# A change to a kernel

A Trainium2 kernel in raw Bass. Each change is traced through the code before it is run; then its result is given, and at the end why.

## The inputs

The reference program's inputs, by name, type and shape:

~~~text
L0_attn_hidden_states: float32 [1, 1024, 512]
L0_attn_Wq_a: float32 [512, 192]
L0_attn_q_a_ln_w: float32 [192]
L0_attn_Wq_b: float32 [192, 6144]
L0_attn_Wkv_a: float32 [512, 128]
L0_attn_kv_a_ln_w: float32 [64]
L0_attn_Wkv_b: float32 [64, 8192]
L0_attn_Wo: float32 [4096, 512]
L0_ffn_gate_w: float32 [1792, 512]
L0_ffn_gate_su: float32 [1792, 4]
L0_ffn_gate_sv: float32 [4, 512]
L0_ffn_up_w: float32 [1792, 512]
L0_ffn_up_su: float32 [1792, 4]
L0_ffn_up_sv: float32 [4, 512]
L0_ffn_down_w: float32 [512, 1792]
L0_ffn_down_su: float32 [512, 4]
L0_ffn_down_sv: float32 [4, 1792]
L1_attn_attn_qkvw: float32 [512, 1536]
L1_attn_attn_qkvb: float32 [1536]
L1_attn_attn_ow: float32 [512, 512]
L1_attn_attn_ob: float32 [512]
L1_ffn_qweight: int32 [512, 512]
L1_ffn_scales: float32 [8192, 1]
L1_ffn_zeros: float32 [8192, 1]
L1_ffn_bias: float32 [512]
~~~

## The kernel

This version passes the check below. Parts that the changes do not touch are left out, as marked.

~~~python
import concourse.bass as bass
from concourse import mybir
from contextlib import ExitStack
F32 = mybir.dt.float32
F32R = mybir.dt.float32r
BF16 = mybir.dt.bfloat16
I32 = mybir.dt.int32
ALU = mybir.AluOpType
ACT = mybir.ActivationFunctionType
AX = mybir.AxisListType
P = 128
S = 1024
D = 512
NT = S // P
ND = D // P
BANK = 512
NHALF = S // BANK
# ... lines 18 to 30 left out
HD = 16
GROUPS = H // 4
MHA_SCALE = float(HD ** -0.5)
QGROUP = 32
def wait(engine, semaphore, value):
    if isinstance(value, int) and value <= 0:
        return
    engine.wait_ge(semaphore, value)
class Semaphores:
    def __init__(self, nc, name):
        self.nc, self.name, self.taken = nc, name, []
    def __call__(self, name):
        self.taken.append(self.nc.alloc_semaphore(name=f"{self.name}_{name}"))
# ... lines 44 to 47 left out
def norm_block(nc, name, x, hT, ident, project=None, out_dram=None, x_dram=None, scalar_work=None, vector_work=None,
               sync_work=None, projected=None, sync_first=None, sync_each=None, pool_work=None):
    with ExitStack() as ctx:
        sem = lambda n: ctx.enter_context(nc.semaphore(f"{name}_{n}"))
        sb = lambda n, s, d=F32: ctx.enter_context(nc.sbuf_tensor(f"{name}_{n}", s, d))
# ... lines 53 to 64 left out
        py = [ctx.enter_context(nc.psum_tensor(f"{name}_py{i}", [P, D], F32)) for i in range(2)]
# ... lines 66 to 73 left out
        if x_dram is not None:
            @block.sync
            def _(sp):
                for n, (first, end) in enumerate(x_tiles):
                    sp.dma_start(x[:, first:end, :], x_dram[first * P:end * P, :].rearrange("(t p) d -> p t d", p=P)
                                 ).then_inc(x_in[n], 16)
        @block.tensor
        def _(pe):
# ... lines 82 to 96 left out
        def _(act):
# ... lines 98 to 114 left out
        def _(dve):
# ... lines 116 to 130 left out
            def take_x(t):
                if x_dram is not None:
                    dve.wait_ge(x_in[sum(t >= end for _, end in x_tiles)], 16)
# ... lines 134 to 181 left out
        if out_dram is not None:
            @block.sync
            def _(sp):
# ... lines 185 to 197 left out
        if pool_work is not None:
            @block.gpsimd
            def _(pool):
                pool_work(pool)
def front(nc, io, ident, m, x, h, pe_scratch, rows_scratch):
    sem = Semaphores(nc, "fr")
    with ExitStack() as ctx:
        sb = lambda n, s, d=F32: ctx.enter_context(nc.sbuf_tensor(f"fr_{n}", s, d))
        NCH = H * ROPE // BANK
        HPC = BANK // ROPE
# ... lines 208 to 211 left out
        WCUT = 8
# ... lines 213 to 247 left out
        half = QR - P
        @block.sync
        def _(sp):
            rows = io["x"].rearrange("(t p) d -> p t d", p=P)
            sp.dma_start(x[:, 0:1, :], rows[:, 0:1, :]).then_inc(x_in[0], 16)
            sp.dma_start(ident[:], io["ident"]).then_inc(ident_in, 16)
            sp.dma_start(x[:, 1:2, :], rows[:, 1:2, :]).then_inc(x_in[1], 16)
            sp.dma_start(w_a[:], io["w_a"]).then_inc(w_a_in, 16)
            for t in range(2, NT, 2):
                sp.dma_start(x[:, t:t + 2, :], rows[:, t:t + 2, :]).then_inc(x_in[1 + t // 2], 16)
# ... lines 258 to 273 left out
        def _(pe):
# ... lines 275 to 298 left out
            def rotary(n):
# ... lines 300 to 307 left out
                tokens, cols = tile_of(t), slice(c * BANK, (c + 1) * BANK)
                for k, (q, weights) in enumerate((
                        (m["q1_hi"][:, tokens], w_pe_hi[:, 0, cols]), (m["q1_hi"][:, tokens], w_pe_lo[:, 0, cols]),
                        (m["q1_lo"][:, tokens], w_pe_hi[:, 0, cols]), (m["q2"][:, tokens], w_pe_hi[:, 1, cols]),
                        (m["q2"][:, tokens], w_pe_lo[:, 1, cols]))):
# ... lines 313 to 338 left out
        def _(act):
# ... lines 340 to 370 left out
            def upper_w(n):
# ... lines 372 to 374 left out
                cols = slice(n % (WCUT // 2) * cut, (n % (WCUT // 2) + 1) * cut)
                nc.scalar.copy(w_pe_hi[:, a, cols], w_pe[:, a, cols]).then_inc(w_hi_ready, 1)
# ... lines 377 to 405 left out
        def _(dve):
# ... lines 407 to 422 left out
            def norm_parts(b):
# ... lines 424 to 436 left out
                for t in range(b * BATCH, (b + 1) * BATCH):
                    latent = raw[:, t, QR:QR + CR].unsqueeze(1).to_broadcast([P, 2, CR])
# ... lines 439 to 452 left out
            def rotate(n):
# ... lines 454 to 456 left out
                heads = lambda ap: ap.rearrange("p (h r) -> p h r", h=HPC)
                table = lambda tab: tab[:, t, :].unsqueeze(1).to_broadcast([P, HPC, ROPE])
                nc.vector.tensor_tensor(heads(rope_a[:, n % 2, :]), heads(pq[n % 4][:]), table(cos), ALU.mult)
                nc.vector.tensor_tensor(heads(rope_b[:, n % 2, :]), heads(pq[n % 4][:]), table(sin), ALU.mult
# ... lines 461 to 484 left out
        def _(pool):
            nc.gpsimd.memset(w_pe_lo[half:P, 1, :].bitcast(F32), 0.0).then_inc(pool_done, 1)
            pool.wait_ge(pool_done, 1)
            for n in range(WCUT):
                a, cut = n // (WCUT // 2), H * ROPE // (WCUT // 2)
                rows = slice(0, P if a == 0 else half)
                cols = slice(n % (WCUT // 2) * cut, (n % (WCUT // 2) + 1) * cut)
                pool.wait_ge(w_hi_ready, n + 1)
                nc.gpsimd.tensor_tensor(w_pe_lo[rows, a, cols], w_pe[rows, a, cols], w_pe_hi[rows, a, cols].bitcast(F32),
# ... lines 494 to 504 left out
def mla_heads(nc, io, ident, m, h, pe_scratch, r_scratch, a_scratch):
    sem = Semaphores(nc, "mh")
    with ExitStack() as ctx:
# ... lines 508 to 523 left out
        spread = sb("spread", [P, BANK])
# ... lines 525 to 537 left out
        inverse_ready, row_out, spread_in = sem("inverse_ready"), sem("row_out"), sem("spread_in")
# ... lines 539 to 567 left out
        def _(sp):
# ... lines 569 to 575 left out
            def spread_rows(i, half):
# ... lines 577 to 581 left out
                for e in range(2):
                    row = r_scratch[i, half, 4 * e:4 * e + 4, :].rearrange("t q -> (t q)").unsqueeze(0)
                    sp.dma_start(spread[e * CR:(e + 1) * CR, :], row.to_broadcast([CR, BANK])).then_inc(spread_in, 16)
# ... lines 585 to 613 left out
        def _(pe):
# ... lines 615 to 636 left out
            def prep_rows(i, half):
                pe.wait_ge(prep_used, row_no(i, half))
                pe.wait_ge(inverse_ready, 2 * i + half + 1)
# ... lines 640 to 679 left out
            def mix_high(i, first, end):
                if first == 0:
# ... lines 682 to 684 left out
                for j in range(first, end):
# ... lines 686 to 726 left out
        def _(act):
# ... lines 728 to 733 left out
            def take_queries(i, half):
                act.wait_ge(prep_ready, queries_no(i, half) + 1)
                for e in range(2):
                    rows = rows_of(e)[0]
                    last = nc.scalar.copy(q_hi[rows, i % 2, e, half_of(half)], prep_ps[rows, :])
                last.then_inc(q_hi_ready, 1)
            def take_rotary(i, e):
                act.wait_ge(pe_in, 16 * (i + 1))
                rows = rows_of(e)[1]
                nc.scalar.copy(q_hi[rows, i % 2, e, :], pe32[rows, :]).then_inc(pe_hi_ready, 1)
# ... lines 744 to 799 left out
        def _(dve):
            nc.vector.tensor_copy(mask[:], m["mask"][:]).then_inc(consts, 1)
            nc.vector.tensor_copy(ident_bf[:], ident[:]).then_inc(consts, 1)
            def lower_absorbed(i):
                dve.wait_ge(absorbed_ready, i + 1)
                for a, rows in enumerate((slice(0, P), TAIL)):
                    last = nc.vector.tensor_tensor(absorbed_lo[rows, a, :], prep_ps[rows, a * P:(a + 1) * P],
                                                   absorbed_hi[rows, a, :].bitcast(F32), ALU.subtract)
# ... lines 808 to 812 left out
            def lower_queries(i, half):
                dve.wait_ge(q_hi_ready, 2 * i + half + 1)
                for e in range(2):
                    rows = rows_of(e)[0]
                    place = (rows, i % 2, e, half_of(half))
                    last = nc.vector.tensor_tensor(q_lo[place], prep_ps[rows, :], q_hi[place].bitcast(F32), ALU.subtract)
# ... lines 819 to 836 left out
            def invert(i, half):
# ... lines 838 to 840 left out
                nc.vector.reciprocal(inverse[:, half, :], sums[:, i % 2, half, :]).then_inc(inverse_ready, 1)
            def take_mix(i, half):
                n = 2 * i + half
                dve.wait_ge(mix_ready, n + 1)
                dve.wait_ge(spread_in, 32 * (n + 1))
                wait(dve, mixed_out, 16 * n)
                nc.vector.tensor_tensor(mixed[:], mix_ps[:], spread[:], ALU.mult).then_inc(mix_taken, 1)
# ... lines 848 to 883 left out
        def _(pool):
            nc.gpsimd.memset(absorbed_lo[QR - P:P, 1, :].bitcast(F32), 0.0).then_inc(zeroed, 1)
            for i in range(PAIRS):
                pool.wait_ge(pe_hi_ready, 2 * (i + 1))
                for half in range(2):
                    for e in range(2):
                        rows = rows_of(e)[1]
                        place = (rows, i % 2, e, half_of(half))
                        nc.gpsimd.tensor_tensor(q_lo[place], pe32[rows, half_of(half)], q_hi[place].bitcast(F32), ALU.subtract
# ... lines 893 to 901 left out
def mla_output(nc, io, ident, m, h, sides, w_in, work, a_scratch, x_dram_out):
    with ExitStack() as ctx:
        sem = lambda n: ctx.enter_context(nc.semaphore(f"mo_{n}"))
# ... lines 905 to 930 left out
        def sync_first(sp):
            sp.wait_ge(sides_split, 2)
            for cols, out, parts in ((slice(0, LEFT), slice(0, RIGHT), (sides_hi, sides_hi, sides_lo)),
                                     (slice(LEFT, LEFT + DOWN), slice(RIGHT, SIDES), (sides_hi, sides_lo, sides_hi))):
                for n, part in enumerate(parts):
                    sp.dma_start(sides[RANK * n:RANK * (n + 1), out].bitcast(F32), part[:, cols]).then_inc(sides_out, 16)
# ... lines 937 to 953 left out
def ffn_inner(nc, io, h, sides, w_in, work, d, down_hi, down_lo):
    with ExitStack() as ctx:
        sem = lambda s: ctx.enter_context(nc.semaphore(f"ff_{s}"))
# ... lines 957 to 972 left out
        def _(sp):
# ... lines 974 to 977 left out
        def _(pe):
# ... lines 979 to 987 left out
            def products(it):
                pe.wait_ge(split, it + 1)
                for half in range(NHALF):
                    wait(pe, d_ready, 2 * it + half - 1)
                    for n, (out, ready) in enumerate(((gate_ps, gate_ready), (up_ps, up_ready))):
                        for k in range(ND):
                            cols = slice(n * D + k * P, n * D + (k + 1) * P)
                            for m, (weights, h) in enumerate(((w_hi, hT_hi), (w_hi, hT_lo), (w_lo, hT_hi))):
                                final = nc.tensor.matmul(out[half][:], weights[:, it % 2, cols], h[:, k, half_of(half)],
                                                         start=k == 0 and m == 0, stop=k == ND - 1 and m == 2)
                        final.then_inc(ready, 1)
# ... lines 999 to 1004 left out
        def _(act):
# ... lines 1006 to 1021 left out
        def _(dve):
# ... lines 1023 to 1047 left out
def mha_inputs(nc, io, h, spare, w_hi, w_lo, hi, lo, scratch):
    with ExitStack() as ctx:
        sem = lambda s: ctx.enter_context(nc.semaphore(f"ai_{s}"))
# ... lines 1051 to 1057 left out
        w_hi_ready, w_ready, ready, full_ready, hi_ready, lo_ready = (sem(s) for s in (
            "w_hi_ready", "w_ready", "ready", "full_ready", "hi_ready", "lo_ready"))
        part_out, v_ready, v_out = [sem(f"part_out{i}") for i in range(3)], sem("v_ready"), [sem(f"v_out{i}") for i in range(2)]
        block = ctx.enter_context(nc.Block())
        NQK = 2 * ND * NHALF
        of = lambda part, c: part[:, ND * c:ND * (c + 1), :]
        @block.sync
        def _(sp):
# ... lines 1066 to 1068 left out
                    for dst, src in ((bias_qk[:], io["bias_qk"]), (bias_v[:], io["bias_v"])):
                        sp.dma_start(dst, src).then_inc(bias_in, 16)
            for n in range(NQK):
                blk, half = divmod(n, NHALF)
                for part, buf, done in ((0, hi, hi_ready), (1, lo, lo_ready)):
                    sp.wait_ge(done, n + 1)
                    sp.dma_start(scratch["qk"][part, blk * P:(blk + 1) * P, half * BANK:(half + 1) * BANK],
                                 buf[:, n % 3, :].bitcast(F32)
                                 ).then_inc(part_out[n % 3], 16)
            for t in range(NT):
                sp.wait_ge(v_ready, t + 1)
                sp.dma_start(scratch["v"][t * P:(t + 1) * P, :], values[t % 2].rearrange("p h r -> p (h r)")
                             ).then_inc(v_out[t % 2], 16)
            for i in range(3):
                sp.wait_ge(part_out[i], 32 * len(range(i, NQK, 3)))
            for i in range(2):
                sp.wait_ge(v_out[i], 16 * NT // 2)
        @block.tensor
        def _(pe):
            for n in range(NQK + NT):
                wait(pe, full_ready, min(n - 3, NQK))
                wait(pe, v_ready, n - 3 - NQK)
                blk, half = divmod(n, NHALF)
                c = blk // ND if n < NQK else 2
                pe.wait_ge(w_ready, c + 1)
                for k in range(ND):
                    for m, (a, b) in enumerate(((0, 0), (0, 1), (1, 0))):
                        weights = of((w_hi, w_lo)[a], c)
                        if n < NQK:
                            left, right = weights[:, k, blk % ND * P:(blk % ND + 1) * P], h[b][:, k, half * BANK:(half + 1) * BANK]
                        else:
                            left, right = h[b][:, k, (n - NQK) * P:(n - NQK + 1) * P], weights[:, k, :]
                        last = nc.tensor.matmul(ps[n % 4][:], left, right, start=k == 0 and m == 0, stop=k == ND - 1 and m == 2)
                last.then_inc(ready, 1)
        @block.scalar
        def _(act):
            def upper(c):
                act.wait_ge(w_in[c], 16)
                nc.scalar.copy(of(w_hi, c), w[c]).then_inc(w_hi_ready, 1)
            upper(0)
            act.wait_ge(bias_in, 32)
            for n in range(NQK):
                blk = n // NHALF
                if n in (1, 3):
                    upper((n + 1) // 2)
                act.wait_ge(ready, n + 1)
                wait(act, lo_ready, n - 2)
                nc.scalar.activation(full[:, n % 3, :], ps[n % 4][:], ACT.Identity, bias=bias_qk[:, blk:blk + 1]
                                     ).then_inc(full_ready, 1)
        @block.vector
        def _(dve):
            def lower(c):
                dve.wait_ge(w_hi_ready, c + 1)
                nc.vector.tensor_tensor(of(w_lo, c), w[c], of(w_hi, c).bitcast(F32), ALU.subtract).then_inc(w_ready, 1)
            for v in values:
                nc.vector.memset(v[:, :, HD:2 * HD], 1.0)
            lower(0)
            for n in range(NQK):
                if n in (1, 3):
                    lower((n + 1) // 2)
                dve.wait_ge(full_ready, n + 1)
                if n >= 3:
                    dve.wait_ge(part_out[n % 3], 32 * (n // 3))
                nc.vector.tensor_copy(hi[:, n % 3, :], full[:, n % 3, :]).then_inc(hi_ready, 1)
                dve.wait_ge(hi_ready, n + 1)
                nc.vector.tensor_tensor(lo[:, n % 3, :], full[:, n % 3, :], hi[:, n % 3, :].bitcast(F32), ALU.subtract
                                        ).then_inc(lo_ready, 1)
            dve.wait_ge(bias_in, 32)
            for t in range(NT):
                dve.wait_ge(ready, NQK + t + 1)
                if t >= 2:
                    dve.wait_ge(v_out[t % 2], 16 * (t // 2))
                nc.vector.tensor_tensor(values[t % 2][:, :, 0:HD], ps[(NQK + t) % 4][:].rearrange("p (h r) -> p h r", h=H),
                                        bias_v[:].rearrange("p (h r) -> p h r", h=H), ALU.add).then_inc(v_ready, 1)
class Shares:
    def __init__(self, nc, layer, scratch):
        sem = lambda n: layer.enter_context(nc.semaphore(f"as_{n}"))
        sb = lambda n, s, d=F32: layer.enter_context(nc.sbuf_tensor(f"as_{n}", s, d))
        self.nc, self.inverse_rows = nc, scratch["inverse_mha"]
        self.hi, self.lo = sb("c_hi", [P, ND, S], F32R), sb("c_lo", [P, ND, S], F32R)
# ... lines 1149 to 1156 stand in the diff
        return slice(64 * (g % 2), 64 * (g % 2) + 64), slice(half * BANK, (half + 1) * BANK)
# ... lines 1158 to 1170 stand in the diff
        dve.wait_ge(self.sums_in[half], 16 * (g + 1))
        wait(dve, self.inverse_out[half], 16 * g)
        self.nc.vector.reciprocal(self.inverse[half][:], self.sums[half][:]).then_inc(self.inverse_ready, 1)
    def spread_inverse(self, sp, g, half):
        rows, cols = self.place(g, half)
        sp.wait_ge(self.inverse_ready, NHALF * g + half + 1)
        sp.dma_start(self.inverse_rows[g, half], self.inverse[half][:]).then_inc(self.inverse_out[half], 16)
# ... lines 1178 to 1189 stand in the diff
        self.nc.gpsimd.tensor_copy(self.hi[rows, k, cols], self.c[rows, cols]).then_inc(self.hi_ready, 1)
        pool.wait_ge(self.hi_ready, b + 1)
        self.nc.gpsimd.tensor_tensor(self.lo[rows, k, cols], self.c[rows, cols], self.hi[rows, k, cols].bitcast(F32), ALU.subtract
                                     ).then_inc(self.ready, 1)
        pool.wait_ge(self.ready, b + 1)
def mha_heads(nc, io, scratch, later, shares):
    with ExitStack() as ctx:
        sem = lambda s: ctx.enter_context(nc.semaphore(f"ah_{s}"))
        sb = lambda n, s, dt=F32: ctx.enter_context(nc.sbuf_tensor(f"ah_{n}", s, dt))
        PARTS = 3 * HD
        DEPTH = 3
        NUNIT = NHALF * NT
        UNITS = GROUPS * NUNIT
        HALF_MAX = 4 * NT
        NMAX = NHALF * HALF_MAX
# ... lines 1205 to 1211 stand in the diff
        v = [sb(f"v{i}", [P, NT, 4 * 2 * HD]) for i in range(DEPTH)]
        out = sb("out", [P, 2, S])
        raw, codes = sb("raw", [P, D]), sb("codes", [P, D], I32)
        zeros, scales = sb("zeros", [P, D]), sb("scales", [P, D])
        bias_f, bias_hi, bias_lo = (sb(n, [P, 2 * D // P]) for n in ("bias_f", "bias_hi_part", "bias_lo_part"))
        minus_half = sb("minus_half", [P, TOTAL])
        minus_max = [sb(f"minus_max{i}", [P, 32]) for i in range(NHALF)]
        rows = [sb(f"rows{i}", [32, P]) for i in range(NHALF)]
        probs = sb("probs", [P, 4, 2 * BANK])
        ring = ctx.enter_context(nc.psum_tensor("ah_ring", [P, 3, BANK], F32))
        score_ps = [ctx.enter_context(nc.psum_tensor(f"ah_score{i}", [P, 2, BANK], F32)) for i in range(2)]
        mix_ps = ctx.enter_context(nc.psum_tensor("ah_mix", [P, BANK], F32))
        later_in, weights_in, pool_done = sem("later_in"), sem("weights_in"), sem("pool_done")
        bias_split, weights_used, bias_in = sem("bias_split"), sem("weights_used"), sem("bias_in")
        stacks_in = [sem(f"stacks_in{i}") for i in range(DEPTH)]
        v_in = [sem(f"v_in{i}") for i in range(DEPTH)]
        rows_in = [sem(f"rows_in{i}") for i in range(NHALF)]
        max_ready, max_taken, cleared, max_joined, rows_ready = (sem(s) for s in (
            "max_ready", "max_taken", "cleared", "max_joined", "rows_ready"))
        scores_ready, probs_ready, mixed, out_taken = (sem(s) for s in ("scores_ready", "probs_ready", "mixed", "out_taken"))
        block = ctx.enter_context(nc.Block())
        qk_rows = scratch["qk"].rearrange("part (kind g p c d) s -> part kind g p d c s", kind=2, g=GROUPS, p=2, c=2)
        v_rows = scratch["v"].rearrange("(t p) n -> p t n", p=P)
# ... lines 1235 to 1241 stand in the diff
        def _(sp):
            def load(g):
                a = g % DEPTH
                wait(sp, scores_ready, 2 * NUNIT * (g - DEPTH + 1))
                for p in range(2):
                    for kind, stack, parts in ((0, q_stack[a], (0, 0, 1)), (1, k_stack[a], (0, 1, 0))):
                        for n, part in enumerate(parts):
                            sp.dma_start(stack[64 * p + n * HD:64 * p + (n + 1) * HD, :, :].bitcast(F32),
                                         qk_rows[part, kind, g, p]).then_inc(stacks_in[a], 16)
                wait(sp, mixed, NUNIT * (g - DEPTH + 1))
                sp.dma_start(v[a][:], v_rows[:, :, 4 * g * 2 * HD:4 * (g + 1) * 2 * HD]).then_inc(v_in[a], 16)
            def put_ones(a):
                for p in range(2):
                    row = 64 * p + PARTS
                    sp.dma_start(k_stack[a][row:row + 1, :, :].bitcast(F32), rows_01[1:2, 0:2]).then_inc(stacks_in[a], 16)
            def put_max(g, half):
                sp.wait_ge(rows_ready, NHALF * g + half + 1)
                for head in range(4):
                    p, c = divmod(head, 2)
                    row = 64 * p + PARTS
                    sp.dma_start(q_stack[g % DEPTH][row:row + 1, c, half * BANK:(half + 1) * BANK].bitcast(F32),
                                 rows[half][4 * head:4 * head + 4, :]).then_inc(rows_in[half], 16)
            def load_weights(k):
                wait(sp, weights_used, k)
                sp.dma_start(raw[:], io["o_w"][:, k, :]).then_inc(weights_in, 16)
                sp.dma_start(codes[:], io["qweight"][k * P:(k + 1) * P, :]).then_inc(weights_in, 16)
                for dst, src in ((zeros, io["zeros"]), (scales, io["scales"])):
                    rows = src[k * P // QGROUP:(k + 1) * P // QGROUP, :].unsqueeze(1)
                    sp.dma_start(dst[:], rows.to_broadcast([P // QGROUP, QGROUP, D])).then_inc(weights_in, 16)
            def put_bias():
                sp.wait_ge(bias_split, 2)
                for n, part in enumerate((bias_hi, bias_lo)):
                    sp.dma_start(later["bias"][n:n + 1, :, :].bitcast(F32), part[:]).then_inc(bias_in, 16)
            for g in range(2):
                put_ones(g)
                load(g)
            put_max(0, 0)
            put_ones(2)
            load(2)
            put_max(0, 1)
            sp.dma_start(bias_f[:], io["biases"]).then_inc(later_in, 16)
            shares.put(sp, 0, 0, out, out_taken)
            put_max(1, 0)
            shares.spread_inverse(sp, 0, 0)
            for g in range(1, GROUPS):
                shares.put(sp, g - 1, 1, out, out_taken)
                put_max(g, 1)
                shares.spread_inverse(sp, g - 1, 1)
                if DEPTH <= g + 2 < GROUPS:
                    load(g + 2)
                if g <= ND:
                    load_weights(g - 1)
                if g == ND + 1:
                    put_bias()
                shares.put(sp, g, 0, out, out_taken)
                if g + 1 < GROUPS:
                    put_max(g + 1, 0)
                shares.spread_inverse(sp, g, 0)
            shares.put(sp, GROUPS - 1, 1, out, out_taken)
            sp.wait_ge(bias_in, 32)
        @block.gpsimd
        def _(pool):
            n = [0]
            def then(instruction):
                n[0] += 1
                instruction.then_inc(pool_done, 1)
                pool.wait_ge(pool_done, n[0])
            nc.gpsimd.memset(later["ones"][:].bitcast(F32), 1.0)
            pool.wait_ge(later_in, 16)
            nc.gpsimd.tensor_copy(bias_hi[:].bitcast(F32R), bias_f[:]).then_inc(bias_split, 1)
            pool.wait_ge(bias_split, 1)
            nc.gpsimd.tensor_tensor(bias_lo[:].bitcast(F32R), bias_f[:], bias_hi[:], ALU.subtract).then_inc(bias_split, 1)
            pool.wait_ge(bias_split, 2)
            def split_weights(k):
                pool.wait_ge(weights_in, 64 * (k + 1))
                then(nc.gpsimd.tensor_copy(later["w_out"][0][:, k, :], raw[:]))
                then(nc.gpsimd.tensor_tensor(later["w_out"][1][:, k, :], raw[:], later["w_out"][0][:, k, :].bitcast(F32),
                                             ALU.subtract))
                then(nc.gpsimd.tensor_copy(raw[:], codes[:]))
                then(nc.gpsimd.tensor_tensor(raw[:], raw[:], zeros[:], ALU.subtract))
# ... lines 1322 to 1333 left out
        def _(pe):
# ... lines 1335 to 1345 left out
            def scores(g, u, c):
# ... lines 1347 to 1351 left out
                for p in range(2):
                    rows = stack_rows(p, PARTS + 1)
                    last = nc.tensor.matmul(score_ps[c][:, p, :], k_stack[a][rows, c, j * P:(j + 1) * P],
                                            q_stack[a][rows, c, half * BANK:(half + 1) * BANK], start=True, stop=True)
                last.then_inc(scores_ready, 1)
            def mix(g, u):
                a = g % DEPTH
                half, j = divmod(u, NT)
                if u == 0:
                    wait(pe, v_in[a], 16 * (g // DEPTH + 1))
                if j == 0:
                    wait(pe, out_taken, NHALF * g + half)
                wait(pe, probs_ready, 2 * (NUNIT * g + u + 1))
                for head in range(4):
                    p, c = divmod(head, 2)
                    rows = slice(32 * head, 32 * head + 32)
                    last = nc.tensor.matmul(mix_ps[rows, :], v[a][:, j, rows], probs[:, 2 * (u % 2) + c, p * BANK:(p + 1) * BANK],
                                            start=j == 0, stop=j == NT - 1)
                last.then_inc(mixed, 1)
            done = 0
            for n in range(UNITS + 1):
                for stage in range(3):
                    while done < maxima_before(n, stage):
                        one_maximum(done)
                        done += 1
                    if n < UNITS and stage < 2:
                        scores(n // NUNIT, n % NUNIT, stage)
                    if n and stage == 2:
                        mix((n - 1) // NUNIT, (n - 1) % NUNIT)
        @block.scalar
        def _(act):
            def take_out(g, half):
                wait(act, mixed, NUNIT * g + NT * (half + 1))
                shares.free_out(act, g, half)
                nc.scalar.copy(out[:, g % 2, half * BANK:(half + 1) * BANK], mix_ps[:]).then_inc(out_taken, 1)
            def exp(g, u, c):
                wait(act, scores_ready, 2 * (NUNIT * g + u) + c + 1)
                wait(act, mixed, NUNIT * g + u - 1)
                nc.scalar.activation(probs[:, 2 * (u % 2) + c, :], score_ps[c][:].rearrange("p e n -> p (e n)"),
                                     ACT.Exp, scale=MHA_SCALE).then_inc(probs_ready, 1)
            for g in range(GROUPS):
                for u in range(NUNIT):
                    exp(g, u, 0)
                    exp(g, u, 1)
                    if u == 0 and g:
                        take_out(g - 1, 1)
                    if u == NT:
                        take_out(g, 0)
            take_out(GROUPS - 1, 1)
        @block.vector
        def _(dve):
            def take_one(m):
                dve.wait_ge(max_ready, m + 1)
                nc.vector.reduce_max(minus_half[:, m:m + 1], ring[:, m % 3, :], AX.X, negate=True).then_inc(max_taken, 1)
            def join(b):
                half = b % NHALF
                if b < NHALF:
                    dve.wait_ge(cleared, NHALF)
                dve.wait_ge(max_taken, HALF_MAX * (b + 1))
                wait(dve, rows_ready, b - 1)
                halves = minus_half[:, HALF_MAX * b:HALF_MAX * (b + 1)].rearrange("q (t c two p) -> q t c two p", c=2, two=2, p=2)
                nc.vector.tensor_tensor(minus_max[half][:, 0:16].rearrange("q (p c t) -> q t c p", p=2, c=2),
                                        halves[:, :, :, 0, :], halves[:, :, :, 1, :], ALU.min).then_inc(max_joined, 1)
            def turn(b):
                half = b % NHALF
                dve.wait_ge(max_joined, b + 1)
                wait(dve, rows_in[half], 16 * 4 * (b // NHALF))
                for k in range(4):
                    quarter = slice(32 * k, 32 * k + 32)
                    last = nc.vector.transpose(rows[half][:, quarter], minus_max[half][quarter, :])
                last.then_inc(rows_ready, 1)
            for half in range(NHALF):
                nc.vector.memset(minus_max[half][:], 0.0).then_inc(cleared, 1)
            m, joined, turned, inverted = 0, 0, 0, 0
            while m < TOTAL:
                take_one(m)
                m += 1
                if turned < joined:
                    turn(turned)
                    turned += 1
# ... lines 1432 to 1438 stand in the diff
                if b >= joined:
                    join(b)
                turn(b)
            for b in range(inverted, NHALF * GROUPS - 1):
                shares.invert(dve, b)
def mha_tail(nc, ident, x, later, shares, out_dram):
    with ExitStack() as ctx:
        sem = lambda n: ctx.enter_context(nc.semaphore(f"at_{n}"))
        sb = lambda n, s, d=F32: ctx.enter_context(nc.sbuf_tensor(f"at_{n}", s, d))
        eps = sb("eps", [P, 1])
        stats, mv = sb("stats", [P, 2, 6]), sb("mv", [P, 3, NT, 2])
        std, rstd, shift = (sb(n, [P, 3, NT]) for n in ("std", "rstd", "shift"))
        yn, zn, hn = sb("yn", [P, 2, D]), sb("zn", [P, 2, D]), sb("hn", [P, 2, D])
        hT_hi, hT_lo = sb("hT_hi", [P, 2, ND, P], F32R), sb("hT_lo", [P, 2, ND, P], F32R)
        py = [ctx.enter_context(nc.psum_tensor(f"at_py{i}", [P, D], F32)) for i in range(2)]
        pz = [ctx.enter_context(nc.psum_tensor(f"at_pz{i}", [P, D], F32)) for i in range(2)]
        pt = [ctx.enter_context(nc.psum_tensor(f"at_pt{i}", [P, ND, P], F32)) for i in range(2)]
        eps_set, dve_done = sem("eps_set"), sem("dve_done")
        y_ready, z_ready, t_ready, y_used, z_used, t_used = (sem(n) for n in (
            "y_ready", "z_ready", "t_ready", "y_used", "z_used", "t_used"))
        hT_hi_ready, hn_ready, summed, out_sum, stored = (sem(n) for n in ("hT_hi_ready", "hn_ready", "summed", "out_sum", "stored"))
        Y, X, Z = range(3)
        var_ready, std_ready, scale_ready = ([sem(f"{n}{i}") for i in range(3)] for n in ("var_ready", "std_ready", "scale_ready"))
        block = ctx.enter_context(nc.Block())
        tokens = lambda t: slice(t * P, (t + 1) * P)
        STEPS = NT + 4
        @block.sync
        def _(sp):
            shares.spread_inverse(sp, GROUPS - 1, 1)
            for t in range(NT):
                sp.wait_ge(out_sum, t + 1)
                sp.dma_start(out_dram[tokens(t), :], x[:, t, :]).then_inc(stored, 16)
            sp.wait_ge(stored, 16 * NT)
        @block.gpsimd
        def _(pool):
            shares.divide(pool, GROUPS - 1, 1)
        @block.tensor
        def _(pe):
            def linear(out, left, weights, bias):
                nc.tensor.matmul(out[:], later["ones"][:], later["bias"][:, bias, :], start=True, stop=False)
                for k in range(ND):
                    for a, b in ((0, 0), (0, 1), (1, 0)):
                        last = nc.tensor.matmul(out[:], left[a][:, k, :], weights[b][:, k, :], start=False, stop=(k, a) == (ND - 1, 1))
                return last
            def project(t):
                if t % 4 == 0:
                    pe.wait_ge(shares.ready, NHALF * (GROUPS - 1) + t // 4 + 1)
                wait(pe, y_used, t - 1)
                linear(py[t % 2], (shares.hi[:, :, tokens(t)], shares.lo[:, :, tokens(t)]), later["w_out"], 0).then_inc(y_ready, 1)
            def turn(t):
                pe.wait_ge(hn_ready, t + 1)
                wait(pe, t_used, t - 1)
                for k in range(ND):
                    last = nc.tensor.transpose(pt[t % 2][:, k, :], hn[:, t % 2, k * P:(k + 1) * P], ident[:])
                last.then_inc(t_ready, 1)
            def second(t):
                pe.wait_ge(t_used, t + 1)
                wait(pe, z_used, t - 1)
                linear(pz[t % 2], (hT_hi[:, t % 2, :, :], hT_lo[:, t % 2, :, :]), later["w_lin"], 1).then_inc(z_ready, 1)
            for n in range(STEPS):
                if n < NT:
                    project(n)
                if 0 <= n - 2 < NT:
                    turn(n - 2)
                if 0 <= n - 3 < NT:
                    second(n - 3)
        @block.scalar
        def _(act):
            def root(kind, t):
                act.wait_ge(var_ready[kind], t + 1)
                nc.scalar.activation(std[:, kind, t:t + 1], mv[:, kind, t, 1:2], ACT.Sqrt, bias=eps[:, 0:1]
                                     ).then_inc(std_ready[kind], 1)
            def normed(kind, t, out, source):
                act.wait_ge(scale_ready[kind], t + 1)
                return nc.scalar.activation(out, source, ACT.Identity, scale=rstd[:, kind, t:t + 1], bias=shift[:, kind, t:t + 1])
            def take_x(t):
                root(X, t)
                wait(act, t_ready, t - 1)
                normed(X, t, hn[:, t % 2, :], x[:, t, :]).then_inc(hn_ready, 1)
            def take_z(t):
# ... lines 1519 to 1540 left out
        def _(dve):
# ... lines 1542 to 1555 left out
            for n in range(STEPS + 1):
                if n == 1:
                    shares.invert(dve, NHALF * GROUPS - 1)
# ... lines 1559 to 1581 left out
def two_layers(nc, io, out_dram):
    with ExitStack() as ctx:
# ... lines 1584 to 1587 left out
        scratch = {"qk": dram("qk", (2, 2 * D, S)), "rows_01": dram("rows_01", (2, 4 * S)),
                   "inverse_mha": dram("inverse_mha", (GROUPS, NHALF, P, 16)), "v": dram("v", (S, H * 2 * HD)),
# ... lines 1590 to 1592 left out
        with ExitStack() as first:
            sb = lambda n, s, dt=F32: first.enter_context(nc.sbuf_tensor(n, s, dt))
            h = (sb("h_hi", [P, ND, S], F32R), sb("h_lo", [P, ND, S], F32R))
            shared = sb("shared", [P, 7 * S], F32R)
            w_in = [first.enter_context(nc.semaphore(f"ff_w_in{i}")) for i in range(2)]
# ... lines 1598 to 1636 left out
        with ExitStack() as layer:
            sb = lambda n, s, dt=F32: layer.enter_context(nc.sbuf_tensor(n, s, dt))
            parts = lambda n, shape: [sb(f"{n}_{part}", shape, F32R) for part in ("hi", "lo")]
# ... lines 1640 to 1644 left out
def layouts(i):
# ... lines 1646 to 1667 left out
    rows = np.arange(P)
# ... lines 1669 to 1688 left out
def kernel(**inputs):
# ... lines 1690 to 1694 left out
    io = {k[3:]: nc.dram_tensor(k, v.shape, mybir.dt.from_np(v.dtype), kind="ExternalInput").ap() for k, v in arrays.items()}
# ... lines 1696 to 1699 left out
~~~

## The check

Each version is built for the chip and then run in the instruction-level simulator with its race detector on. The run must end, and the outputs must be finite and agree with the reference within bounds. A version can fail by a data race, a semaphore race, a deadlock, NaN or inf, wrong values, a read of memory that it has not written, or a refusal by the build. The simulator fills memory that was never written with NaN and refuses most reads of bytes that still belong to an earlier tile.

## Change 1, to the kernel above

~~~diff
--- before.py
+++ after.py
@@ -1149,8 +1149,8 @@
         self.c, self.spread = sb("c", [P, S]), sb("spread", [P, S])
         self.sums = [sb(f"sums{i}", [P, 16]) for i in range(NHALF)]
         self.inverse = [sb(f"inverse{i}", [P, 16]) for i in range(NHALF)]
-        self.c_in, self.sums_in, self.inverse_out, self.spread_in = (
-            [sem(f"{n}{i}") for i in range(NHALF)] for n in ("c_in", "sums_in", "inverse_out", "spread_in"))
+        self.sums_in, self.inverse_out = ([sem(f"{n}{i}") for i in range(NHALF)] for n in ("sums_in", "inverse_out"))
+        self.c_in, self.spread_in = ([[sem(f"{n}_{r}{i}") for i in range(NHALF)] for r in range(2)] for n in ("c_in", "spread_in"))
         self.inverse_ready, self.multiplied, self.hi_ready, self.ready = (
             sem(n) for n in ("inverse_ready", "multiplied", "hi_ready", "ready"))
     def place(self, g, half):
@@ -1158,13 +1158,14 @@
     def put(self, sp, g, half, out, out_taken):
         rows, cols = self.place(g, half)
         sp.wait_ge(out_taken, NHALF * g + half + 1)
-        wait(sp, self.ready, NHALF * (g - 1) + half + 1)
+        wait(sp, self.ready, NHALF * (g - 2) + half + 1)
+        wait(sp, self.inverse_ready, NHALF * (g - 1) + half + 1)
         sp.dma_start(self.sums[half][:], out[HD:P:2 * HD, g % 2, cols]).then_inc(self.sums_in[half], 16)
         for n in range(4):
             first = rows.start + n * HD
-            sp.dma_start(self.c[first:first + HD, cols], out[2 * HD * n:2 * HD * n + HD, g % 2, cols]).then_inc(self.c_in[half], 16)
+            sp.dma_start(self.c[first:first + HD, cols], out[2 * HD * n:2 * HD * n + HD, g % 2, cols]).then_inc(self.c_in[g % 2][half], 16)
     def free_out(self, act, g, half):
-        wait(act, self.c_in[half], 64 * (g - 1))
+        wait(act, self.c_in[g % 2][half], 64 * (g // 2))
         wait(act, self.sums_in[half], 16 * (g - 1))
     def invert(self, dve, b):
         g, half = divmod(b, NHALF)
@@ -1178,12 +1179,12 @@
         sp.wait_ge(self.inverse_out[half], 16 * (g + 1))
         wait(sp, self.ready, NHALF * (g - 2) + half + 1)
         heads = self.inverse_rows[g, half].rearrange("(n t) q -> n (t q)", n=4).unsqueeze(1)
-        sp.dma_start(self.spread[rows, cols], heads.to_broadcast([4, HD, BANK])).then_inc(self.spread_in[half], 16)
+        sp.dma_start(self.spread[rows, cols], heads.to_broadcast([4, HD, BANK])).then_inc(self.spread_in[g % 2][half], 16)
     def divide(self, pool, g, half):
         rows, cols = self.place(g, half)
         b, k = NHALF * g + half, g // 2
-        pool.wait_ge(self.c_in[half], 64 * (g + 1))
-        pool.wait_ge(self.spread_in[half], 16 * (g + 1))
+        pool.wait_ge(self.c_in[g % 2][half], 64 * (k + 1))
+        pool.wait_ge(self.spread_in[g % 2][half], 16 * (k + 1))
         self.nc.gpsimd.tensor_tensor(self.c[rows, cols], self.c[rows, cols], self.spread[rows, cols], ALU.mult
                                      ).then_inc(self.multiplied, 1)
         pool.wait_ge(self.multiplied, b + 1)
@@ -1205,7 +1206,7 @@
         TOTAL = NMAX * GROUPS
         PER_UNIT = NMAX // NUNIT
         LEAD = 6 * PER_UNIT
-        FIRST = HALF_MAX + 4
+        FIRST = HALF_MAX + LEAD
         STACK_DMAS = 12
         q_stack = [sb(f"q_stack{i}", [P, 2, S], F32R) for i in range(DEPTH)]
         k_stack = [sb(f"k_stack{i}", [P, 2, S], F32R) for i in range(DEPTH)]
@@ -1235,7 +1236,7 @@
         rows_01 = scratch["rows_01"].rearrange("n (h s) -> n h s", h=4)
         stack_rows = lambda p, count: slice(64 * p, 64 * p + count)
         def maxima_before(n, stage):
-            at = lambda unit: min(FIRST + 7 * unit, HALF_MAX + LEAD + PER_UNIT * unit, TOTAL)
+            at = lambda unit: min(FIRST + PER_UNIT * unit, TOTAL)
             now, then = at(n), at(n + 1)
             return (now, min(now + (then - now + 1) // 2, then), min(now + (3 * (then - now) + 2) // 4, then))[stage]
         @block.sync
@@ -1432,7 +1433,7 @@
                 if m - 2 >= HALF_MAX * (joined + 1):
                     join(joined)
                     joined += 1
-                if m >= HALF_MAX * (inverted + 1) + LEAD + 13 * PER_UNIT:
+                if m >= HALF_MAX * (inverted + 1) + LEAD + 14 * PER_UNIT:
                     shares.invert(dve, inverted)
                     inverted += 1
             for b in range(turned, NHALF * GROUPS):
~~~

### Trace

Step 1. Hunks in order.
- `Shares.__init__`: `c_in` and `spread_in` become nested lists, indexed by group parity and then half; `sums_in` and `inverse_out` keep one semaphore per half. Four more semaphores.
- `put`: the `ready` threshold goes from `g - 1` to `g - 2`; a new wait on `inverse_ready` is added; the `c` DMAs increment `c_in[g % 2][half]`.
- `free_out`: waits `c_in[g % 2][half]` for `64 * (g // 2)`.
- `spread_inverse`, `divide`: parity-indexed semaphores, thresholds on `k + 1`.
- `FIRST` becomes `HALF_MAX + LEAD`; `maxima_before` keeps one line of slope `PER_UNIT`.
- The DVE threshold for `invert` moves from 13 to 14 units.

Step 2. Constants. HD = 16 and D = 512; the line defining H is left out, but the `p (h r) -> p h r` views of D columns imply H = 32, so GROUPS = 8. NT = 8, NHALF = 2, NUNIT = 16, UNITS = 128, HALF_MAX = 32, NMAX = 64, TOTAL = 512, PER_UNIT = 4, LEAD = 24. `FIRST` goes from 36 to 56, and `LEAD` is assigned on the line above it. The generator unpacks into two names, each `[r][i]`; names such as `c_in_00` do not collide with `sums_in0`. The four extra semaphores are small against the 256 the Trainium skill gives a NeuronCore, of which some are reserved; the visible names of the `ah_` block number 23 and `as_` now 16.

Step 3. Is `c` overwritten too soon? `place` gives partitions `64 * (g % 2)` onward, so group g shares bytes with g-2 only. `put(2, 0)` waits `ready` >= 1, raised by the last of the three pool instructions of `divide(0, 0)`. `put(3, 1)` waits 2*1+1+1 = 4, which is `divide(1, 1)`, b = 3. `put(7, 1)` waits 12, b = 11, which is g = 5, half 1. For g = 1 the DMAs write partitions 64 to 127 while pool may still work on 0 to 63: disjoint. The relaxed threshold covers the buffer exactly.

Step 4. `sums[half]` has no parity, so the old `g - 1` wait protected it too. Does the new line replace that? `put(1, 0)` waits `inverse_ready` >= 1, incremented by `reciprocal` of b = 0, the reader of `sums[0]`. `put(1, 1)` waits 2, b = 1. `put(7, 1)` waits 14, b = 13, g = 6, half 1. The count comes from one engine in b order, so the value names the right reader. The WAR closes on that added wait.

Step 5. Could partial increments of two DMAs mix on one semaphore? The Trainium skill warns that two DMAs in flight on one semaphore can satisfy a count early.
- `sums_in[half]`: group g's DMA issues after `invert` of g-1, which itself waited 16*g, so the earlier DMA has landed.
- `c_in[r][half]`: g and g-2 share it. `put(g)` waits `ready` of g-2, and `divide(g-2)` had waited 64*((g-2)//2 + 1), all four DMAs landed.
- `spread_in[r][half]`: `spread_inverse` keeps `wait(sp, self.ready, NHALF * (g - 2) + half + 1)`, the same argument.
With the old single `c_in[half]`, groups g and g-1 would now overlap; the parity split removes that overlap.

Step 6. Thresholds. `divide(0)`: k = 0, 64 and 16. `divide(3)`: parity 1, k = 1, 128 and 32, from groups 1 and 3. `divide(7, 1)` in the tail: k = 3, 256 and 64, from groups 1, 3, 5, 7. Every count is reachable.

Step 7. `free_out` guards `out[:, g % 2, ...]`, read by the DMAs of g-2. g = 0, 1: 64*0, skipped, first uses. g = 2: `c_in[0]` >= 64, group 0. g = 3: `c_in[1]` >= 64, group 1. g = 7: 192, groups 1, 3, 5. The sums read is covered by 16*(g-1), groups 0 to g-2. By Step 5, group g-1's increments cannot complete that count early. Group g's own increments follow `out_taken`, after this wait. Nothing is left open here.

Step 8. Does the new SP wait make a cycle? SP order is put(b=0), spread_inverse(0), put(1), spread_inverse(1), put(2), and so on. `spread_inverse(b-1)` already waited `inverse_ready` >= b, and `put(b)` wants b-1. The added wait is always met on arrival. The `ready` wait is weaker than before. No new edge blocks.

Step 9. Maxima schedule. Old: min(36+7n, 56+4n, 512); the second arm rules from n = 7. New: 56+4n throughout, so only units 0 to 6 change. Stages add 0, 2, 3. Unit 0 now follows 56 maxima instead of 36. Does any of these 56 wait on something behind `scores(0, 0, 0)`? They belong to group 0, whose stacks SP loads before `put_max(0, 0)`. DVE takes them freely: join(0) at m = 34, turn(0) at m = 35, neither waiting on scores, with `rows_in` threshold 0. The ring of three slots therefore drains. Group 1 maxima begin at index 64, about unit 2; `load(1)` also stands before `put_max(0, 0)`, and its waits are at or below 0. The body of `one_maximum` is left out, so its own waits are not seen.

Step 10. DVE inversion. invert(0) now runs at m = 32+24+56 = 112; the 112th maximum is issued at n = 14. It needs `sums_in[0]`, from put(0), needing take_out(0, 0): exp of unit 8 and mixed >= 8, which PE gives at n = 8. SP before put(0) needs rows_ready 2 at m = 67, unit 3. Satisfied well ahead.
Middle: invert(b) falls at unit 8b+14; put(b) becomes possible at unit 8b+8, after spread_inverse(b-1) at unit 8b+6. put_max(b) follows put(b-2), at unit 8b-8, while turn(b) is at about 8b-5; it is needed at unit 8b. spread_inverse(b-2) sits after it, at unit 8b-2. One unit later than before still precedes the next put(b-1) at 8b.
load(3) follows spread_inverse(0, 1), invert(1) at m = 144, unit 22; group 3 maxima begin at index 192, unit 34, and its score and mix waits, 32 and 16, are met by unit 17.

Step 11. End. 32*(i+1)+80 <= 512 gives i up to 12, so 13 inversions in the loop; 76 gave 13 as well. invert(12) is at m = 496, unit 110, against put(12) at 104. After the loop join and turn of b = 15, then inverts 13 and 14, and the tail does 15. put_max(7, 1) needs rows_ready 16, which comes before those last inverts, so no cycle appears. at(120) = 512 covers the last half.

Step 12. Remaining omitted code: the pool schedule of `divide` calls and other possible uses of `FIRST` are not printed. Printed callers go through the changed methods, and pool's threshold names agree. No operand, shape or tile size changes, and no buffer grows.

Step 13. Weighing. No fault stands. The riskiest new access is the early DMA into `sums[half]` while group g-1's divide is unfinished; `wait(sp, self.inverse_ready, NHALF * (g - 1) + half + 1)` closes it, and the parity semaphores close the overlapping counts. The forecast is a pass, with the unseen pool order and `one_maximum` as the residual doubt.

Verdict before the run: it passes the check (chance of passing: 92 in 100).

### Result

The version passed the check. It also gave the right result on a Trainium2 chip.

## Why change 1 passed

A near version failed with a semaphore race:

~~~text
SemaphoreRace: SP (I-12634) increments semaphore 163:as_spread_in0 from 16 to 32 and is not ordered after Pool (I-12954)'s wait for it >= 16, which can be met by SP (I-12583) (incremented it to 16) and also by this update: on hardware the wait may pass after either.
~~~

From that version to this one (the hunks that bear on the fault; one other is left out):

~~~diff
--- before.py
+++ after.py
@@ -1150,6 +1150,6 @@
         self.sums = [sb(f"sums{i}", [P, 16]) for i in range(NHALF)]
         self.inverse = [sb(f"inverse{i}", [P, 16]) for i in range(NHALF)]
-        self.c_in, self.sums_in, self.inverse_out, self.spread_in = (
-            [sem(f"{n}{i}") for i in range(NHALF)] for n in ("c_in", "sums_in", "inverse_out", "spread_in"))
+        self.sums_in, self.inverse_out = ([sem(f"{n}{i}") for i in range(NHALF)] for n in ("sums_in", "inverse_out"))
+        self.c_in, self.spread_in = ([[sem(f"{n}_{r}{i}") for i in range(NHALF)] for r in range(2)] for n in ("c_in", "spread_in"))
         self.inverse_ready, self.multiplied, self.hi_ready, self.ready = (
             sem(n) for n in ("inverse_ready", "multiplied", "hi_ready", "ready"))
@@ -1181,10 +1180,10 @@
         wait(sp, self.ready, NHALF * (g - 2) + half + 1)
         heads = self.inverse_rows[g, half].rearrange("(n t) q -> n (t q)", n=4).unsqueeze(1)
-        sp.dma_start(self.spread[rows, cols], heads.to_broadcast([4, HD, BANK])).then_inc(self.spread_in[half], 16)
+        sp.dma_start(self.spread[rows, cols], heads.to_broadcast([4, HD, BANK])).then_inc(self.spread_in[g % 2][half], 16)
     def divide(self, pool, g, half):
         rows, cols = self.place(g, half)
         b, k = NHALF * g + half, g // 2
-        pool.wait_ge(self.c_in[half], 64 * (g + 1))
-        pool.wait_ge(self.spread_in[half], 16 * (g + 1))
+        pool.wait_ge(self.c_in[g % 2][half], 64 * (k + 1))
+        pool.wait_ge(self.spread_in[g % 2][half], 16 * (k + 1))
         self.nc.gpsimd.tensor_tensor(self.c[rows, cols], self.c[rows, cols], self.spread[rows, cols], ALU.mult
                                      ).then_inc(self.multiplied, 1)
~~~

The easiest break was `spread_in`. `divide` waits on it from Pool, and SP may now run a group ahead because `put` asks only for `ready` of group g-2. The version splits the semaphore: `spread_in[g % 2][half]`, awaited for `16 * (k + 1)`. The next increment of the same semaphore comes from group g+2. There `wait(sp, self.ready, NHALF * (g - 2) + half + 1)` holds SP until Pool finished `divide(g)`, hence passed its wait.

The near version kept `self.spread_in[half]` with `16 * (g + 1)`. For g = 1, half 0, the `ready` threshold is -1, so `wait` emits nothing. The other waits of `spread_inverse`, on `inverse_ready` and `inverse_out`, do not involve Pool. The message fits: I-12583 takes `as_spread_in0` to 16, I-12634 takes it from 16 to 32, and I-12954 waits for 16; likely these are groups 0 and 1 of half 0. The near version's `put` and `free_out` fall in the left-out hunk; the message shows that no wait there orders SP after Pool's wait.

Before the change, `put` waited for `ready` of g-1, which ordered it. The rule comes from the message. The skill's DMA page adds that two DMAs in flight on one semaphore can fill a count early; no chip run of the near version is given.

The trace in hindsight. The forecast was right. Step 5 decided it: `ready` of g-2 follows Pool's waits, for `c_in` and `spread_in` alike. It spells out the old-semaphore overlap only for `c_in`, while the message names `spread_in`.

One false count: Step 10, "rows_ready 2 at m = 67, unit 3". `maxima_before(2, 2)` is 64 + 3 = 67, so it falls in unit 2, stage 2. Likewise its "about 8b-5" is 8b-6; neither changes the order.

Step 13 credits the new `inverse_ready` wait. It holds, though Step 8 shows it is already met on SP: `spread_inverse` for b-1 awaited b, and `put` for b needs b-1.

Steps 9 and 12 rested on left-out lines (`one_maximum`, Pool's `divide` schedule). The pass settles those doubts for the simulator, and the stated chip result was right.

To carry over. When a relaxed wait lets a producer run one group further ahead, check for every counting semaphore that the next increment is ordered after the consumer's earlier wait or after the increments which that wait counted; if neither holds, add a wait that orders it, or split the semaphore by the reuse distance that the remaining wait enforces.
